# Conditioned layer-norm gated feed-forward block with quantised weights and activations

A Trainium2 kernel in raw Bass, and a series of changes to it. Each change is traced through the code, then its result is given.

The kernel handles `T` tiles through a conditioned down and up projection, a layer norm, a gated feed-forward block with quantised weights and activations, and a residual add. Its asserts and the four entries of `back` fix the sizes: `T` = 8, `KEEP` = 4, `HC` = 2, `IC` = 6, `NPAIR` = 3, `Q` = 4. Each engine runs its own program, and the engines meet only through counted semaphores such as `pair_ps`, `pair_sb`, `umax_ok` and `sig_ok`. The tensor engine fills pairs of PSUM banks, the scalar engine copies them into `gbuf` and `ubuf`, the vector engine takes maxima and products, the GPSIMD engine quantises, and the sync engine spills and reloads half of the up tiles. The four `uslot` places each hold two up tiles in turn, so `copy_up` at `n` = 12, 15, 18 and 21 waits on the spill and on the maxima of the slot's first tile.

## The inputs

The reference program's inputs, by name, type and shape:

~~~text
x: float32 [8, 512, 256]
itok_B_0_6: int32 [8]
L0_cond_down_w: float32 [8, 256, 128]
L0_cond_down_b: float32 [8, 128]
L0_cond_up_w: float32 [8, 128, 256]
L0_cond_up_b: float32 [8, 256]
L0_cond_ln_g: float32 [8, 256]
L0_cond_ln_b: float32 [8, 256]
L0_ffn_w_gate: float32 [768, 256]
L0_ffn_w_up: float32 [768, 256]
L0_ffn_w_down: float32 [256, 768]
~~~

## The kernel

This version passes the check below.

~~~python
from contextlib import ExitStack
import concourse.bass as bass
from concourse import mybir
P = 128
F32 = mybir.dt.float32
I16 = mybir.dt.int16
I32 = mybir.dt.int32
ALU = mybir.AluOpType
ACT = mybir.ActivationFunctionType
AX = mybir.AxisListType
BLOCK = 32
W_QMAX = 7.0
A_QMAX = 32767.0
TINY = 1e-12
LN_EPS = 1e-5
SIG_STEPS = 65536.0
INT_ROUND = 1.5 * 2.0 ** 23
def adaln_ffn_kernel(nc, x, profile, down_w, down_b, up_w, up_b, ln_g, ln_b, w_gate, w_up, w_down, out):
    T, S, H = x.shape
    NPROF, _, K = down_w.shape
    I = w_gate.shape[0]
    Q = S // P
    HC, IC = H // P, I // P
    NPAIR = IC // 2
    TE = HC * S
    TI = IC * S
    HALF = TI // 2
    WN = HC * I
    KEEP = T // 2
    UPS_BESIDE_GATE, UMAX_BESIDE_GATE, SPREAD_H_AT, HABS_BESIDE_UP = 16, 7, 17, 7
    ACT_BLOCKS = 3
    WARM = (7, 7, 8, 7, 14)
    assert S == 512 and K == P and IC % 2 == 0 and T % 4 == 0 and Q % 2 == 0
    x_t = x.rearrange("t (p q) h -> t p (q h)", q=Q)
    out_t = out.rearrange("t (p q) h -> t p (q h)", q=Q)
    spill = nc.dram_tensor("up_spill", [KEEP, P, TI], F32, kind="Internal").ap()
    with ExitStack() as ctx:
        def sb(name, shape, dt=F32):
            return ctx.enter_context(nc.sbuf_tensor(name, shape, dt))
        def sem(name):
            return ctx.enter_context(nc.semaphore(name))
        gbuf = sb("gbuf", [P, (T + 1) * TI])
        wgT = gbuf[:, 0:WN]
        CQ = T * TE
        UQ0 = CQ - HALF
        ubuf = sb("ubuf", [P, CQ + KEEP * TI])
        wuT = sb("wuT", [P, WN])
        wdT = sb("wdT", [P, WN])
        gint = sb("gint", [P, 2, HALF], I16)
        NPC = 1 + 2 * HC
        ids = sb("ids", [NPROF, T], I32)
        hot = sb("hot", [NPROF, T])
        prof_i = sb("prof_i", [NPROF, 1], I32)
        prof = sb("prof", [NPROF, 1])
        sc = sb("sc", [P, 32])
        mx = sb("mx", [P, 3 * T])
        mx2 = sb("mx2", [P, 2 * T + 1])
        top = sb("top", [P, T + 1])
        topi = sb("topi", [P, 1], I16)
        pm = sb("pm", [P, 2])
        row = sb("row", [1, 2])
        ones = sb("ones", [1, P])
        ident = sb("ident", [P, P])
        ps = ctx.enter_context(nc.psum_tensor("ps", [P, 8, 512], F32))
        h16 = gbuf[:, 0:T * TI].bitcast(I16)
        uq16 = ubuf[:, UQ0:UQ0 + T * HALF].bitcast(I16)
        def hq(t, half):
            return h16[:, bass.ds(2 * TI * t + HALF * half, HALF)]
        def habs(t):
            return h16[:, 2 * TI * t + TI:2 * TI * (t + 1)]
        def freed(t):
            return gbuf[:, TI * t + HALF:TI * (t + 1)]
        def gtile(t, half=None):
            o = TI * t + TI
            return gbuf[:, bass.ds(o, TI)] if half is None else gbuf[:, bass.ds(o + HALF * half, HALF)]
        def uslot(s):
            return ubuf[:, bass.ds(CQ + TI * s, TI)]
        at = [WN]
        def cut(buf, n):
            at[0] += n
            return buf[:, at[0] - n:at[0]]
        xs = [cut(gbuf, TE) for _ in range(T)]
        wd = [cut(gbuf, HC * K) for _ in range(T)]
        wu = [cut(gbuf, H) for _ in range(T)]
        bu = [cut(gbuf, H) for _ in range(T)]
        xT = [cut(gbuf, TE) for _ in range(2)]
        xb = [cut(gbuf, TE) for _ in range(2)]
        ys = [cut(gbuf, TE) for _ in range(2)]
        yn = [cut(gbuf, TE) for _ in range(2)]
        zT = [cut(gbuf, S) for _ in range(2)]
        prows = cut(gbuf, K + 2 * H)[0:NPROF, :]
        NB = WN // BLOCK
        wscale = cut(gbuf, 3 * 2 * NB).rearrange("p (m k n) -> p m k n", m=3, k=2)
        stats = cut(gbuf, 2 * Q * 6).rearrange("p (s q n) -> p s q n", s=2, q=Q)
        assert at[0] <= (T + 1) * TI
        at[0] = CQ
        wnat = [cut(ubuf, WN) for _ in range(3)]
        wdeq = [cut(ubuf, WN) for _ in range(3)]
        pcols = cut(ubuf, NPC * T).rearrange("p (n t) -> p n t", t=T)
        mv = cut(ubuf, 2 * Q * 2).rearrange("p (s q n) -> p s q n", s=2, q=Q)
        rstd, nmean, nmr = (cut(ubuf, 2 * Q).rearrange("p (s q) -> p s q", s=2) for _ in range(3))
        half_neg = cut(ubuf, Q)
        assert at[0] <= CQ + KEEP * TI
        assert HALF == WN
        turn16 = [wuT[:, :].bitcast(I16), gint[:, :, :].rearrange("p a n -> p (a n)")]
        oq32 = [ubuf[:, TI * s:TI * (s + 1)] for s in range(2)]
        xr = [freed(T - 4 + s)[:, 0:TE] for s in range(2)]
        ot = [freed(T - 2 + s)[:, 0:TE] for s in range(2)]
        assert 2 * TI <= UQ0 and TE <= HALF
        back = [[ubuf[:, 0:TI]], [ubuf[:, TI:2 * TI]], [freed(0), freed(1)], [freed(2), freed(3)]]
        assert T - KEEP == len(back)
        def pieces_of(t):
            if t >= KEEP:
                return back[t - KEEP]
            return [uslot(0)[:, HALF * h:HALF * (h + 1)] for h in range(2)] if t == 0 else [uslot(t)]
        ends = [sum(len(pieces_of(i)) for i in range(t + 1)) for t in range(T)]
        ids_in, prow_in = sem("ids_in"), sem("prow_in")
        x_in = [sem(f"x_in{t}") for t in range(T)]
        w_in = [sem(f"w_in{t}") for t in range(T)]
        wnat_in = [sem(f"wnat_in{m}") for m in range(3)]
        const_ok, hot_ok = sem("const_ok"), sem("hot_ok")
        pcol_ps, pcol_sb = sem("pcol_ps"), sem("pcol_sb")
        pow_ok, yn2_ok = sem("pow_ok"), sem("yn2_ok")
        xT_ps, xT_sb, z_ps, z_sb, y_ps, y_sb = (sem(n) for n in ("xT_ps", "xT_sb", "z_ps", "z_sb", "y_ps", "y_sb"))
        xb_ok, stat_ok, mv_ok, var_ok, rstd_ok, yn_ok = (sem(n) for n in ("xb_ok", "stat_ok", "mv_ok", "var_ok", "rstd_ok", "yn_ok"))
        c_ps, c_sb, cmax_ok = sem("c_ps"), sem("c_sb"), sem("cmax_ok")
        wamax_ok, wscale_ok, wwhole_ok, wint_ok, wdeq_ok, wT_ps, wT_sb = (
            sem(n) for n in ("wamax_ok", "wscale_ok", "wwhole_ok", "wint_ok", "wdeq_ok", "wT_ps", "wT_sb"))
        max_ok, maxT_ps, max_row, max_bc = (sem(n) for n in ("max_ok", "maxT_ps", "max_row", "max_bc"))
        calc = sem("calc")
        cround, cq_ok = sem("cround"), sem("cq_ok")
        pair_ps = sem("pair_ps")
        pair_sb = sem("pair_sb")
        gmax_ok, umax_ok = sem("gmax_ok"), sem("umax_ok")
        gtop_ok, top_ok, neg_ok = sem("gtop_ok"), sem("top_ok"), sem("neg_ok")
        kg_ok, kh_ok, ku_ok = sem("kg_ok"), sem("kh_ok"), sem("ku_ok")
        gint_ok, sig_ok, sigq_ok, h_ok = (sem(n) for n in ("gint_ok", "sig_ok", "sigq_ok", "h_ok"))
        spilled = sem("spilled")
        reload = [sem(f"reload{i}") for i in range(T - KEEP)]
        hq_ok, habs_ok, uq_ok, uabs_ok, omax_ok = (sem(n) for n in ("hq_ok", "habs_ok", "uq_ok", "uabs_ok", "omax_ok"))
        oq16_ok, oq32_ok, o_ps, o_sb = (sem(n) for n in ("oq16_ok", "oq32_ok", "o_ps", "o_sb"))
        xr_in = [sem(f"xr_in{s}") for s in range(2)]
        stored = [sem(f"stored{s}") for s in range(2)]
        turns = [[(1, wuT, 0, 8, 6)], [(1, wuT, 8, 12, 6), (2, wdT, 0, 4, 7)], [(2, wdT, 4, 12, 6)]]
        NTURN = len(turns)
        assert IC * HC == 12
        S_C, INV_C, S_G, K_G, S_U, K_U, S_H, K_H, S_HU, S_O, K_O, S_GS, NS_G, TMP = range(14)
        def col(k):
            return sc[:, k:k + 1]
        ctx.enter_context(nc.allow_non_contiguous_dma(reason="rows of biases"))
        block = ctx.enter_context(nc.Block())
        @block.sync
        def _(sp):
            sp.dma_start(xs[0], x_t[0]).then_inc(x_in[0], 16)
            sp.dma_start(ids[:, :], profile.rearrange("(a t) -> a t", a=1).to_broadcast([NPROF, T])).then_inc(ids_in, 16)
            sp.dma_start(prows[:, 0:K], down_b).then_inc(prow_in, 16)
            sp.dma_start(prows[:, K:K + H], ln_g).then_inc(prow_in, 16)
            sp.dma_start(prows[:, K + H:K + 2 * H], ln_b).then_inc(prow_in, 16)
            sp.wait_ge(ids_in, 16)
            for t in range(T):
                r = sp.value_load(ids[0:1, t:t + 1], min_val=0, max_val=NPROF - 1)
                sp.dma_start(wd[t].rearrange("p (c k) -> p c k", c=HC),
                             down_w[bass.ds(r, 1), :, :].rearrange("a (c p) k -> p (a c) k", p=P)).then_inc(w_in[t], 16)
                sp.dma_start(wu[t], up_w[bass.ds(r, 1), :, :].rearrange("a k h -> k (a h)")).then_inc(w_in[t], 16)
                sp.dma_start(bu[t], up_b[bass.ds(r, 1), :].to_broadcast([P, H])).then_inc(w_in[t], 16)
                if t + 1 < T:
                    sp.dma_start(xs[t + 1], x_t[t + 1]).then_inc(x_in[t + 1], 16)
                for m, (after, w) in enumerate(((0, w_gate), (T - 2, w_up), (T - 1, w_down))):
                    if t == after:
                        sp.dma_start(wnat[m].rearrange("p (c k) -> p c k", k=w.shape[1]),
                                     w.rearrange("(c p) k -> p c k", p=P)).then_inc(wnat_in[m], 16)
            for n in range(KEEP):
                sp.wait_ge(pair_sb, 3 + NPAIR * (T + 1 + n))
                sp.dma_start(spill[n], uslot(n)).then_inc(spilled, 16)
                sp.wait_ge(spilled, 16 * n + 16)
            sp.wait_ge(pair_ps, 2 * T * NPAIR)
            for i, places in enumerate(back):
                if len(places) > 1:
                    sp.wait_ge(omax_ok, ends[2 * (i - 1) - 1])
                for k, place in enumerate(places):
                    n = TI // len(places)
                    sp.dma_start(place, spill[i][:, n * k:n * (k + 1)]).then_inc(reload[i], 16)
            sp.wait_ge(omax_ok, ends[T - 3])
            for s in range(2):
                sp.dma_start(xr[s], x_t[s]).then_inc(xr_in[s], 16)
            with sp.Fori(0, T // 2 - 1) as k:
                for s in range(2):
                    sp.wait_ge(o_sb, 2 * k + s + 1)
                    sp.wait_ge(omax_ok, ends[T - 1])
                    sp.dma_start(out_t[bass.ds(2 * k + s, 1)].rearrange("a p n -> p (a n)"), ot[s]).then_inc(stored[s], 16)
                    sp.dma_start(xr[s], x_t[bass.ds(2 * k + 2 + s, 1)].rearrange("a p n -> p (a n)")).then_inc(xr_in[s], 16)
            sp.wait_ge(o_sb, T - 1)
            sp.dma_start(out_t[T - 2], ot[0]).then_inc(stored[0], 16)
            for h in range(2):
                sp.wait_ge(o_sb, T + h)
                sp.dma_start(out_t[T - 1][:, S * h:S * (h + 1)], ot[1][:, S * h:S * (h + 1)]).then_inc(stored[1], 16)
            sp.wait_ge(stored[0], 16 * (T // 2))
            sp.wait_ge(stored[1], 16 * (T // 2 + 1))
        @block.gpsimd
        def _(pool):
            pool.memset(ones[:, :], 1.0).then_inc(const_ok, 1)
            pool.memset(ident[:, :], 0.0).then_inc(const_ok, 1)
            pool.wait_ge(const_ok, 2)
            pool.affine_select(out=ident[:, :], in_=ident[:, :], compare_op=ALU.not_equal, fill=1.0, base=0,
                               pattern=[[-1, P]], channel_multiplier=1).then_inc(const_ok, 1)
            pool.memset(half_neg[:, :], -0.5).then_inc(const_ok, 1)
            pool.iota(prof_i[:, :], pattern=[[0, 1]], base=0, channel_multiplier=1).then_inc(const_ok, 1)
            def add_bias(t):
                pool.wait_ge(x_in[t], 16)
                pool.wait_ge(w_in[t], 48)
                if t >= 2:
                    pool.wait_ge(y_sb, t - 1)
                pool.tensor_tensor(xb[t % 2].rearrange("p (q h) -> p q h", q=Q),
                                   xs[t].rearrange("p (q h) -> p q h", q=Q),
                                   bu[t].rearrange("p (a h) -> p a h", a=1).to_broadcast([P, Q, H]),
                                   ALU.add).then_inc(xb_ok, 1)
            def quantise_weight(m):
                pool.wait_ge(wscale_ok, m + 1)
                wide, fine = (v.rearrange("p (n b) -> p n b", b=BLOCK) for v in (wnat[m], wdeq[m]))
                s, inv = (wscale[:, m, k, :].rearrange("p (n a) -> p n a", a=1).to_broadcast([P, NB, BLOCK]) for k in (0, 1))
                pool.tensor_tensor(fine, wide, inv, ALU.mult).then_inc(wint_ok, 1)
                pool.wait_ge(wint_ok, 3 * m - 2)
                pool.tensor_scalar(wdeq[m], wdeq[m], 1.0, INT_ROUND, ALU.mult, ALU.add).then_inc(wint_ok, 1)
                pool.wait_ge(wint_ok, 3 * m - 1)
                pool.tensor_scalar(wdeq[m], wdeq[m], -INT_ROUND, 1.0, ALU.add, ALU.mult).then_inc(wint_ok, 1)
                pool.wait_ge(wint_ok, 3 * m)
                pool.tensor_tensor(fine, fine, s, ALU.mult).then_inc(wdeq_ok, 1)
            add_bias(0)
            add_bias(1)
            for t in range(T):
                pool.wait_ge(var_ok, t + 1)
                pool.tensor_tensor(rstd[:, t % 2, :], rstd[:, t % 2, :], half_neg[:, :], ALU.pow).then_inc(pow_ok, 1)
                pool.wait_ge(pow_ok, t + 1)
                pool.tensor_tensor(nmr[:, t % 2, :], nmean[:, t % 2, :], rstd[:, t % 2, :], ALU.mult).then_inc(rstd_ok, 1)
                if t + 2 < T:
                    add_bias(t + 2)
            quantise_weight(1)
            quantise_weight(2)
            pool.wait_ge(kg_ok, 1)
            for g in range(2 * T):
                if g >= 2:
                    pool.wait_ge(h_ok, g - 1)
                pool.tensor_scalar(gint[:, g % 2, :], gtile(g // 2, g % 2), col(K_G), -1.0, ALU.mult, ALU.mult)\
                    .then_inc(gint_ok, 1)
            pool.wait_ge(top_ok, 1)
            pool.tensor_scalar(topi[:, :], top[:, T:T + 1], col(K_G), -1.0, ALU.mult, ALU.mult).then_inc(gint_ok, 1)
            pool.wait_ge(kh_ok, 1)
            for t in range(T):
                if t:
                    pool.wait_ge(hq_ok, t)
                    pool.wait_ge(habs_ok, t)
                pool.tensor_scalar(h16[:, 2 * TI * t:2 * TI * t + TI], gtile(t), col(K_H), -1.0, ALU.mult, ALU.mult)\
                    .then_inc(hq_ok, 1)
            pool.wait_ge(ku_ok, 1)
            done = 0
            for t in range(T):
                if t >= KEEP:
                    pool.wait_ge(reload[t - KEEP], 16 * len(back[t - KEEP]))
                if t:
                    pool.wait_ge(uq_ok, done)
                    pool.wait_ge(uabs_ok, done)
                at_ = 0
                for src in pieces_of(t):
                    n = src.shape[1]
                    pool.tensor_scalar(uq16[:, TI * t + at_:TI * t + at_ + n], src, col(K_U), 1.0, ALU.mult, ALU.mult)\
                        .then_inc(uq_ok, 1)
                    at_ += n
                    done += 1
        @block.scalar
        def _(act):
            def copy_xT(t):
                act.wait_ge(xT_ps, t + 1)
                if t >= 2:
                    act.wait_ge(z_ps, t - 1)
                act.activation(xT[t % 2], ps[:, 0:HC, :], ACT.Copy).then_inc(xT_sb, 1)
            def relu_z(t):
                act.wait_ge(z_ps, t + 1)
                if t >= 2:
                    act.wait_ge(y_ps, t - 1)
                act.activation(zT[t % 2], ps[:, 2, :], ACT.Relu, bias=pcols[:, 0, t:t + 1]).then_inc(z_sb, 1)
            def scale_c(t):
                act.wait_ge(c_ps, t + 1)
                for c in range(HC):
                    act.activation(ubuf[:, TE * t + S * c:TE * t + S * (c + 1)], ps[:, 5 + c, :], ACT.Identity,
                                   scale=pcols[:, 1 + c, t:t + 1], bias=pcols[:, 1 + HC + c, t:t + 1]).then_inc(c_sb, 1)
            copy_xT(0)
            act.wait_ge(pcol_ps, 1)
            act.activation(pcols[:, :, :], ps[:, 7, 0:NPC * T].rearrange("p (n t) -> p n t", t=T), ACT.Copy).then_inc(pcol_sb, 1)
            act.wait_ge(pcol_sb, 1)
            def normalise(t, blocks):
                act.wait_ge(rstd_ok, t + 1)
                if t >= 2:
                    act.wait_ge(c_ps, t - 1)
                for q in blocks:
                    ins = act.activation(yn[t % 2][:, H * q:H * (q + 1)], ys[t % 2][:, H * q:H * (q + 1)], ACT.Identity,
                                         scale=rstd[:, t % 2, q:q + 1], bias=nmr[:, t % 2, q:q + 1])
                ins.then_inc(yn_ok, 1)
            for t in range(T):
                relu_z(t)
                if t >= 2:
                    scale_c(t - 2)
                if t + 1 < T:
                    copy_xT(t + 1)
                if t >= 1:
                    normalise(t - 1, range(ACT_BLOCKS))
            scale_c(T - 2)
            normalise(T - 1, range(Q // 2))
            scale_c(T - 1)
            def copy_weights(r):
                act.wait_ge(wT_ps, r + 2)
                for _, wT, lo, hi, bank in turns[r]:
                    banks = (hi - lo) // 4
                    act.activation(wT[:, P * lo:P * hi], ps[:, bank:bank + banks, :].rearrange("p b n -> p (b n)"),
                                   ACT.Copy).then_inc(wT_sb, 1)
            def copy_gate(t):
                for q in range(NPAIR):
                    act.wait_ge(pair_ps, NPAIR * t + q + 1)
                    act.wait_ge(max_bc, 1)
                    act.activation(gbuf[:, bass.ds(TI + TI * t + 2 * S * q, 2 * S)], ps[:, 2 * q:2 * q + 2, :],
                                   ACT.Copy).then_inc(pair_sb, 1)
            act.wait_ge(wT_ps, 1)
            for b in range(NPAIR):
                act.activation(wgT[:, 4 * P * b:4 * P * (b + 1)], ps[:, b, :], ACT.Copy).then_inc(pair_sb, 1)
            with act.Fori(0, T - NTURN) as t:
                copy_gate(t)
            for r in range(NTURN):
                copy_weights(r)
                copy_gate(T - NTURN + r)
            def copy_up(n):
                k, q = n // NPAIR, n % NPAIR
                act.wait_ge(pair_ps, NPAIR * T + n + 1)
                if k >= KEEP and q == 0:
                    act.wait_ge(spilled, 16 * (k - KEEP + 1))
                    act.wait_ge(umax_ok, NPAIR * (k - KEEP + 1))
                o = CQ + TI * (k % KEEP) + 2 * S * q
                act.activation(ubuf[:, o:o + 2 * S], ps[:, 2 * q:2 * q + 2, :], ACT.Copy).then_inc(pair_sb, 1)
            def gate_sigmoid(g):
                act.wait_ge(gint_ok, g + 1)
                if g == 0:
                    act.wait_ge(neg_ok, 1)
                if g == 2 * T - 2:
                    act.wait_ge(gtop_ok, T)
                act.activation(gtile(g // 2, g % 2), gint[:, g % 2, :], ACT.Sigmoid, scale=col(NS_G)).then_inc(sig_ok, 1)
            def abs_h(t):
                if t == 0:
                    act.wait_ge(kh_ok, 1)
                else:
                    act.wait_ge(hq_ok, t)
                    act.wait_ge(habs_ok, t)
                act.activation(habs(t), gtile(t), ACT.Abs, scale=col(K_H)).then_inc(habs_ok, 1)
            ups = 0
            for g in range(2 * T):
                while ups < (g + 1) * UPS_BESIDE_GATE // (2 * T):
                    copy_up(ups)
                    ups += 1
                gate_sigmoid(g)
            act.wait_ge(gint_ok, 2 * T + 1)
            act.activation(top[:, T:T + 1], topi[:, :], ACT.Sigmoid, scale=col(NS_G)).then_inc(sig_ok, 1)
            heads = 0
            while ups < T * NPAIR:
                copy_up(ups)
                ups += 1
                if T * NPAIR - HABS_BESIDE_UP <= ups < T * NPAIR:
                    abs_h(heads)
                    heads += 1
            act.wait_ge(ku_ok, 1)
            for t in range(T):
                if t >= KEEP:
                    act.wait_ge(reload[t - KEEP], 16 * len(back[t - KEEP]))
                if t >= 2:
                    act.wait_ge(omax_ok, ends[t - 2])
                at_ = 0
                for src in pieces_of(t):
                    n = src.shape[1]
                    act.activation(turn16[t % 2][:, at_:at_ + n], src, ACT.Abs, scale=col(K_U)).then_inc(uabs_ok, 1)
                    at_ += n
                if t >= 1 and heads < T:
                    abs_h(heads)
                    heads += 1
            def widen(k, s):
                o, i = (v.rearrange("p (j n) -> p j n", j=IC) for v in (oq32[s], turn16[s]))
                for q in range(Q):
                    act.wait_ge(oq16_ok, 2 * Q * k + Q * s + q + 1)
                    act.activation(o[:, :, P * q:P * (q + 1)], i[:, :, P * q:P * (q + 1)], ACT.Copy).then_inc(oq32_ok, 1)
            for s in range(2):
                widen(0, s)
            with act.Fori(1, T // 2) as k:
                for s in range(2):
                    act.wait_ge(o_ps, 4 * k + 2 * s - 2)
                    widen(k, s)
        @block.vector
        def _(dve):
            count = [0]
            def small(ins):
                count[0] += 1
                ins.then_inc(calc, 1)
                dve.wait_ge(calc, count[0])
            def reduce_abs(o, i):
                return dve.tensor_reduce(o, i, AX.X, ALU.max, apply_absolute_value=True)
            rounds = [0]
            def global_max(sources):
                rounds[0] += 1
                for k, s in enumerate(sources):
                    small(dve.reduce_max(pm[:, k:k + 1], s, AX.X))
                dve.sem_inc(max_ok, 1)
                dve.wait_ge(maxT_ps, rounds[0])
                n = len(sources)
                dve.tensor_reduce(row[:, 0:n], ps[0:1, 7, 0:n * P].rearrange("a (n p) -> a n p", p=P), AX.X,
                                  ALU.max).then_inc(max_row, 1)
                dve.wait_ge(max_bc, rounds[0])
                return [ps[:, 7, 256 + k:257 + k] for k in range(n)]
            def scale_factor(maximum, unit, s_, k_, last=None):
                small(dve.tensor_scalar(col(TMP), maximum, col(unit), 1.0 / A_QMAX, ALU.mult, ALU.mult))
                small(dve.tensor_scalar(col(s_), col(TMP), TINY, None, ALU.max))
                small(dve.reciprocal(col(TMP), col(s_)))
                ins = dve.tensor_scalar(col(k_), col(TMP), col(unit), None, ALU.mult)
                if last is None:
                    small(ins)
                else:
                    ins.then_inc(last, 1)
            dve.wait_ge(const_ok, 5)
            dve.wait_ge(ids_in, 16)
            small(dve.tensor_copy(prof[:, :], prof_i[:, :]))
            dve.tensor_scalar(hot[:, :], ids[:, :], prof[:, 0:1], None, ALU.is_equal).then_inc(hot_ok, 1)
            def weight_scales(m):
                dve.wait_ge(wnat_in[m], 16)
                reduce_abs(wscale[:, m, 1, :], wnat[m].rearrange("p (n b) -> p n b", b=BLOCK)).then_inc(wamax_ok, 1)
                dve.wait_ge(wamax_ok, m + 1)
                small(dve.tensor_scalar(wscale[:, m, 0, :], wscale[:, m, 1, :], 1.0 / W_QMAX, TINY, ALU.mult, ALU.max))
                dve.reciprocal(wscale[:, m, 1, :], wscale[:, m, 0, :]).then_inc(wscale_ok, 1)
            def gate_weights(step):
                wide, whole, fine = (v.rearrange("p (n b) -> p n b", b=BLOCK) for v in (wnat[0], gint[:, 0, :], wdeq[0]))
                ws, winv = (wscale[:, 0, k, :].rearrange("p (n a) -> p n a", a=1).to_broadcast([P, NB, BLOCK]) for k in (0, 1))
                if step == 0:
                    weight_scales(0)
                if step == 1:
                    dve.wait_ge(wscale_ok, 1)
                    dve.tensor_tensor(whole, wide, winv, ALU.mult).then_inc(wwhole_ok, 1)
                if step == 2:
                    dve.wait_ge(wwhole_ok, 1)
                    dve.tensor_tensor(fine, whole, ws, ALU.mult).then_inc(wdeq_ok, 1)
            def normalise(t, blocks):
                s = t % 2
                dve.wait_ge(rstd_ok, t + 1)
                if t >= 2:
                    dve.wait_ge(c_ps, t - 1)
                for q in blocks:
                    ins = dve.tensor_scalar(yn[s][:, H * q:H * (q + 1)], ys[s][:, H * q:H * (q + 1)],
                                            mv[:, s, q, 0:1], rstd[:, s, q:q + 1], ALU.subtract, ALU.mult)
                ins.then_inc(yn2_ok, 1)
            def take_cmax(t):
                dve.wait_ge(c_sb, HC * (t + 1))
                reduce_abs(mx[:, t:t + 1], ubuf[:, TE * t:TE * (t + 1)]).then_inc(cmax_ok, 1)
            for t in range(T):
                s = t % 2
                dve.wait_ge(y_ps, t + 1)
                dve.wait_ge(xb_ok, t + 1)
                if t >= 2:
                    dve.wait_ge(yn_ok, t - 1)
                    dve.wait_ge(yn2_ok, t - 1)
                dve.tensor_tensor(ys[s], ps[:, 3:5, :].rearrange("p a n -> p (a n)"), xb[s], ALU.add).then_inc(y_sb, 1)
                dve.wait_ge(y_sb, t + 1)
                for q in range(Q):
                    dve.bn_stats(stats[:, s, q, :], ys[s][:, H * q:H * (q + 1)]).then_inc(stat_ok, 1)
                for q in range(Q):
                    dve.wait_ge(stat_ok, Q * t + q + 1)
                    ins = dve.bn_aggr(mv[:, s, q, :], stats[:, s, q, :])
                ins.then_inc(mv_ok, 1)
                dve.wait_ge(mv_ok, t + 1)
                dve.tensor_scalar(nmean[:, s, :], mv[:, s, :, 0], -1.0, None, ALU.mult)
                dve.tensor_scalar(rstd[:, s, :], mv[:, s, :, 1], LN_EPS, None, ALU.add).then_inc(var_ok, 1)
                gate_weights(t)
                if t >= 3:
                    take_cmax(t - 3)
                if t < T - 1:
                    normalise(t, range(ACT_BLOCKS, Q))
            normalise(T - 1, range(Q // 2, Q))
            for t in range(T - 3, T - 1):
                take_cmax(t)
            for c in range(HC):
                dve.wait_ge(c_sb, HC * (T - 1) + c + 1)
                reduce_abs(mx[:, T - 1 + c:T + c], ubuf[:, TE * (T - 1) + S * c:TE * (T - 1) + S * (c + 1)])\
                    .then_inc(cmax_ok, 1)
            dve.wait_ge(cmax_ok, T - 1 + HC)
            cmax, = global_max([mx[:, 0:T - 1 + HC]])
            small(dve.tensor_scalar(col(S_C), cmax, 1.0 / A_QMAX, TINY, ALU.mult, ALU.max))
            small(dve.reciprocal(col(INV_C), col(S_C)))
            with dve.Fori(0, T) as t:
                ct = ubuf[:, bass.ds(TE * t, TE)]
                dve.tensor_scalar(ct, ct, col(INV_C), INT_ROUND, ALU.mult, ALU.add).then_inc(cround, 1)
                dve.wait_ge(cround, t + 1)
                dve.tensor_scalar(ct, ct, INT_ROUND, None, ALU.subtract).then_inc(cq_ok, 1)
            for m in (1, 2):
                weight_scales(m)
            def take_gmax(t):
                for q in range(NPAIR):
                    dve.wait_ge(pair_sb, 3 + NPAIR * t + q + 1)
                    reduce_abs(mx[:, bass.ds(NPAIR * t + q, 1)],
                               gbuf[:, bass.ds(TI + TI * t + 2 * S * q, 2 * S)]).then_inc(gmax_ok, 1)
            def take_top(t):
                dve.reduce_max(top[:, bass.ds(t, 1)], gtile(t), AX.X).then_inc(gtop_ok, 1)
            with dve.Fori(0, T - 1) as t:
                take_gmax(t)
                take_top(t)
            take_gmax(T - 1)
            dve.wait_ge(gmax_ok, NPAIR * T)
            gmax, = global_max([mx[:, 0:NPAIR * T]])
            scale_factor(gmax, S_C, S_G, K_G, kg_ok)
            dve.tensor_scalar(col(NS_G), col(S_G), -1.0, None, ALU.mult).then_inc(neg_ok, 1)
            take_top(T - 1)
            dve.wait_ge(gtop_ok, T)
            dve.reduce_max(top[:, T:T + 1], top[:, 0:T], AX.X).then_inc(top_ok, 1)
            def take_umax(n):
                k, q = n // NPAIR, n % NPAIR
                dve.wait_ge(pair_sb, 3 + NPAIR * T + n + 1)
                o = CQ + TI * (k % KEEP) + 2 * S * q
                reduce_abs(mx[:, n:n + 1], ubuf[:, o:o + 2 * S]).then_inc(umax_ok, 1)
            taken = 0
            for g in range(2 * T):
                gt = gtile(g // 2, g % 2)
                dve.wait_ge(sig_ok, g + 1)
                dve.tensor_scalar(gt.bitcast(I32), gt, SIG_STEPS, SIG_STEPS - 1.0, ALU.mult, ALU.min).then_inc(sigq_ok, 1)
                dve.wait_ge(sigq_ok, g + 1)
                dve.tensor_tensor_reduce(out=gt, in0=gt.bitcast(I32), in1=gint[:, g % 2, :], scale=1.0, scalar=0.0,
                                         op0=ALU.mult, op1=ALU.max, accum_out=mx2[:, g:g + 1]).then_inc(h_ok, 1)
                while taken < (g + 1) * UMAX_BESIDE_GATE // (2 * T):
                    take_umax(taken)
                    taken += 1
            dve.wait_ge(sig_ok, 2 * T + 1)
            small(dve.tensor_scalar(top[:, 0:1].bitcast(I32), top[:, T:T + 1], SIG_STEPS, SIG_STEPS - 1.0, ALU.mult, ALU.min))
            small(dve.scalar_tensor_tensor(mx2[:, 2 * T:2 * T + 1], top[:, 0:1].bitcast(I32), -1.0, topi[:, :],
                                           ALU.mult, ALU.mult))
            small(dve.tensor_scalar(col(S_GS), col(S_G), 1.0 / SIG_STEPS, None, ALU.mult))
            dve.wait_ge(h_ok, 2 * T)
            hmax, = global_max([mx2[:, 0:2 * T + 1]])
            scale_factor(hmax, S_GS, S_H, K_H, kh_ok)
            for n in range(taken, NPAIR * T):
                take_umax(n)
            dve.wait_ge(umax_ok, NPAIR * T)
            umax, = global_max([mx[:, 0:NPAIR * T]])
            scale_factor(umax, S_C, S_U, K_U, ku_ok)
            for t in range(T):
                at_ = 0
                for k, src in enumerate(pieces_of(t)):
                    done, n = ends[t] - len(pieces_of(t)) + k, src.shape[1]
                    dve.wait_ge(habs_ok, t + 1)
                    dve.wait_ge(uabs_ok, done + 1)
                    if done:
                        dve.wait_ge(omax_ok, done)
                    dve.tensor_tensor_reduce(out=ps[:, 0:IC, :].rearrange("p b n -> p (b n)")[:, 0:n],
                                             in0=habs(t)[:, at_:at_ + n], in1=turn16[t % 2][:, at_:at_ + n],
                                             scale=1.0, scalar=0.0, op0=ALU.mult, op1=ALU.max,
                                             accum_out=mx2[:, done:done + 1]).then_inc(omax_ok, 1)
                    at_ += n
            dve.wait_ge(omax_ok, ends[T - 1])
            small(dve.tensor_scalar(col(S_HU), col(S_H), col(S_U), None, ALU.mult))
            omax, = global_max([mx2[:, 0:ends[T - 1]]])
            scale_factor(omax, S_HU, S_O, K_O)
            def round_product(t, s):
                a, b = h16[:, bass.ds(2 * TI * t, TI)], uq16[:, bass.ds(TI * t, TI)]
                for q in range(Q):
                    o, i, j = (v.rearrange("p (j n) -> p j n", j=IC)[:, :, P * q:P * (q + 1)] for v in (turn16[s], a, b))
                    dve.scalar_tensor_tensor(o, i, col(K_O), j, ALU.mult, ALU.mult).then_inc(oq16_ok, 1)
            def add_residual(k, s, wait_stored=True):
                t = 2 * k + s
                dve.wait_ge(o_ps, 2 * t + 2)
                dve.wait_ge(xr_in[s], 16 * k + 16)
                if wait_stored:
                    dve.wait_ge(stored[s], 16 * k)
                dve.scalar_tensor_tensor(ot[s], ps[:, 2 * s:2 * s + 2, :].rearrange("p a n -> p (a n)"), col(S_O),
                                         xr[s], ALU.mult, ALU.add).then_inc(o_sb, 1)
            dve.wait_ge(hq_ok, T)
            dve.wait_ge(uq_ok, ends[T - 1])
            for s in range(2):
                round_product(s, s)
            for s in range(2):
                dve.wait_ge(oq32_ok, Q * (s + 1))
                round_product(2 + s, s)
                add_residual(0, s, wait_stored=False)
            with dve.Fori(1, T // 2 - 1) as k:
                for s in range(2):
                    dve.wait_ge(oq32_ok, 2 * Q * k + Q * (s + 1))
                    round_product(2 * k + 2 + s, s)
                    add_residual(k, s)
            add_residual(T // 2 - 1, 0)
            for h in range(2):
                dve.wait_ge(o_ps, 2 * T - 1 + h)
                dve.wait_ge(xr_in[1], 16 * (T // 2))
                dve.wait_ge(stored[1], 16 * (T // 2 - 1))
                dve.scalar_tensor_tensor(ot[1][:, S * h:S * (h + 1)], ps[:, 2 + h, :], col(S_O), xr[1][:, S * h:S * (h + 1)],
                                         ALU.mult, ALU.add).then_inc(o_sb, 1)
        @block.tensor
        def _(pe):
            def keep_clock(n, bank=6):
                for k in range(n):
                    pe.matmul(ps[:, bank, 0:P], ident[:, :], ident[:, :], start=k == 0, stop=k == n - 1)
            pe.wait_ge(const_ok, 5)
            keep_clock(WARM[0])
            def transpose_x(t):
                pe.wait_ge(x_in[t], 16)
                if t >= 1:
                    pe.wait_ge(xT_sb, t)
                for c in range(HC):
                    for q in range(Q):
                        ins = pe.transpose(ps[:, c, P * q:P * (q + 1)], xs[t][:, H * q + P * c:H * q + P * (c + 1)], ident[:, :])
                ins.then_inc(xT_ps, 1)
            def project_down(t):
                pe.wait_ge(w_in[t], 48)
                pe.wait_ge(xT_sb, t + 1)
                if t >= 1:
                    pe.wait_ge(z_sb, t)
                for c in range(HC):
                    ins = pe.matmul(ps[:, 2, :], wd[t][:, K * c:K * (c + 1)], xT[t % 2][:, S * c:S * (c + 1)],
                                    start=c == 0, stop=c == HC - 1)
                ins.then_inc(z_ps, 1)
            def project_up(t):
                pe.wait_ge(z_sb, t + 1)
                if t >= 1:
                    pe.wait_ge(y_sb, t)
                for q in range(Q):
                    ins = pe.matmul(ps[:, 3 + q // 2, H * (q % 2):H * (q % 2 + 1)], zT[t % 2][:, P * q:P * (q + 1)],
                                    wu[t], start=True, stop=True)
                ins.then_inc(y_ps, 1)
            def transpose_y(t):
                pe.wait_ge(yn_ok, t + 1)
                pe.wait_ge(yn2_ok, t + 1)
                if t >= 1:
                    pe.wait_ge(c_sb, HC * t)
                for c in range(HC):
                    for q in range(Q):
                        ins = pe.transpose(ps[:, 5 + c, P * q:P * (q + 1)], yn[t % 2][:, H * q + P * c:H * q + P * (c + 1)], ident[:, :])
                ins.then_inc(c_ps, 1)
            transpose_x(0)
            pe.wait_ge(prow_in, 48)
            pe.wait_ge(hot_ok, 1)
            for n in range(NPC):
                ins = pe.matmul(ps[:, 7, T * n:T * (n + 1)], prows[:, P * n:P * (n + 1)], hot[:, :], start=True, stop=True)
            ins.then_inc(pcol_ps, 1)
            for t in range(T):
                project_down(t)
                if t >= 2:
                    transpose_y(t - 2)
                if t + 1 < T:
                    transpose_x(t + 1)
                project_up(t)
            transpose_y(T - 2)
            def turn_weight(m, lo, hi, bank):
                pe.wait_ge(wdeq_ok, m + 1)
                for n in range(lo, hi):
                    if m < 2:
                        c, j = n // IC, n % IC
                        src = wdeq[m][:, H * j + P * c:H * j + P * (c + 1)]
                    else:
                        j, c = n // HC, n % HC
                        src = wdeq[m][:, I * c + P * j:I * c + P * (j + 1)]
                    ins = pe.transpose(ps[:, bank + (n - lo) // 4, P * ((n - lo) % 4):P * ((n - lo) % 4 + 1)], src, ident[:, :])
                return ins
            turn_weight(0, 0, IC * HC, 0).then_inc(wT_ps, 1)
            keep_clock(WARM[1], bank=7)
            transpose_y(T - 1)
            rounds = [0]
            def spread_max(n):
                rounds[0] += 1
                pe.wait_ge(max_ok, rounds[0])
                for k in range(n):
                    ins = pe.transpose(ps[0:1, 7, P * k:P * (k + 1)], pm[:, k:k + 1], ident[:, :])
                ins.then_inc(maxT_ps, 1)
                pe.wait_ge(max_row, rounds[0])
                pe.matmul(ps[:, 7, 256:256 + n], ones[:, :], row[:, 0:n], start=True, stop=True).then_inc(max_bc, 1)
            spread_max(1)
            keep_clock(WARM[2])
            pe.wait_ge(pair_sb, 3)
            def project(wT, position, counted, pairs=range(NPAIR)):
                for q in pairs:
                    pe.wait_ge(pair_sb, NPAIR * counted + q + 1)
                    for j in (2 * q, 2 * q + 1):
                        for c in range(HC):
                            ins = pe.matmul(ps[:, j, :], wT[:, I * c + P * j:I * c + P * (j + 1)],
                                            ubuf[:, bass.ds(TE * position + S * c, S)], start=c == 0, stop=c == HC - 1)
                    ins.then_inc(pair_ps, 1)
            with pe.Fori(0, T - NTURN) as t:
                pe.wait_ge(cq_ok, t + 1)
                project(wgT, t, t)
            copied = 0
            for r in range(NTURN):
                if r:
                    pe.wait_ge(wT_sb, copied)
                for m, _, lo, hi, bank in turns[r]:
                    ins = turn_weight(m, lo, hi, bank)
                    copied += 1
                ins.then_inc(wT_ps, 1)
                pe.wait_ge(cq_ok, T - NTURN + r + 1)
                project(wgT, T - NTURN + r, T - NTURN + r)
            pe.wait_ge(wT_sb, copied)
            project(wuT, KEEP, T, range(1))
            spread_max(1)
            project(wuT, KEEP, T, range(1, NPAIR))
            with pe.Fori(1, KEEP) as n:
                project(wuT, KEEP + n, T + n)
            at_h, some = divmod(SPREAD_H_AT - NPAIR * KEEP, NPAIR)
            with pe.Fori(0, at_h) as n:
                project(wuT, n, T + KEEP + n)
            project(wuT, at_h, T + KEEP + at_h, range(some))
            spread_max(1)
            project(wuT, at_h, T + KEEP + at_h, range(some, NPAIR))
            with pe.Fori(at_h + 1, KEEP) as n:
                project(wuT, n, T + KEEP + n)
            spread_max(1)
            pe.wait_ge(omax_ok, ends[T - 2])
            keep_clock(WARM[3])
            spread_max(1)
            keep_clock(WARM[4])
            def project_out(k, s):
                for q in range(Q):
                    pe.wait_ge(oq32_ok, 2 * Q * k + Q * s + q + 1)
                    for j in range(IC):
                        ins = pe.matmul(ps[:, 2 * s + q // 2, H * (q % 2):H * (q % 2 + 1)],
                                        oq32[s][:, S * j + P * q:S * j + P * (q + 1)],
                                        wdT[:, H * j:H * (j + 1)], start=j == 0, stop=j == IC - 1)
                    if q % 2:
                        ins.then_inc(o_ps, 1)
            pe.wait_ge(pair_sb, 3 + 2 * T * NPAIR)
            for s in range(2):
                project_out(0, s)
            with pe.Fori(1, T // 2) as k:
                for s in range(2):
                    pe.wait_ge(o_sb, 2 * k + s - 1)
                    project_out(k, s)
_INS = ["x", "itok_B_0_6", "L0_cond_down_w", "L0_cond_down_b", "L0_cond_up_w", "L0_cond_up_b", "L0_cond_ln_g",
        "L0_cond_ln_b", "L0_ffn_w_gate", "L0_ffn_w_up", "L0_ffn_w_down"]
def kernel(**inputs):
    import numpy as np
    import concourse.bacc as bacc
    from concourse import mybir as mb
    from concourse.bass_utils import run_bass_kernel_spmd
    nc = bacc.Bacc("TRN2", target_bir_lowering=False, num_devices=1)
    arrays, args = {}, []
    for name in _INS:
        a = np.ascontiguousarray(inputs[name])
        arrays[f"in_{name}"] = a
        args.append(nc.dram_tensor(f"in_{name}", a.shape, mb.dt.from_np(a.dtype), kind="ExternalInput").ap())
    shape = inputs["x"].shape
    args.append(nc.dram_tensor("out_0", shape, mb.dt.float32, kind="ExternalOutput").ap())
    adaln_ffn_kernel(nc, *args)
    r = run_bass_kernel_spmd(nc, [arrays], core_ids=[0])
    return r.results[0]["out_0"]
~~~

## The check

Each version is built for the chip and then run in the instruction-level simulator with its race detector on. The run must end, and the outputs must be finite and agree with the reference within bounds. A version can fail by a data race (a PSUM bank conflict among them), a semaphore race, a deadlock, NaN or inf, wrong values, a read of memory that it has not written, or a refusal by the build. The simulator fills memory that was never written with NaN and refuses most reads of bytes that still belong to an earlier tile.

## Change 1, to the kernel above

~~~diff
--- before.py
+++ after.py
@@ -27,7 +27,8 @@
     HALF = TI // 2
     WN = HC * I
     KEEP = T // 2
-    UPS_BESIDE_GATE, UMAX_BESIDE_GATE, SPREAD_H_AT, HABS_BESIDE_UP = 16, 7, 17, 7
+    UPS_BESIDE_GATE, UMAX_BESIDE_GATE, SPREAD_H_AT, HABS_BESIDE_UP = 14, 3, 17, 8
+    TOP_AT = 4
     ACT_BLOCKS = 3
     WARM = (7, 7, 8, 7, 14)
     assert S == 512 and K == P and IC % 2 == 0 and T % 4 == 0 and Q % 2 == 0
@@ -132,7 +133,7 @@
         pair_ps = sem("pair_ps")
         pair_sb = sem("pair_sb")
         gmax_ok, umax_ok = sem("gmax_ok"), sem("umax_ok")
-        gtop_ok, top_ok, neg_ok = sem("gtop_ok"), sem("top_ok"), sem("neg_ok")
+        gtop_ok, top_ok, topi_ok, topsig_ok, neg_ok = (sem(n) for n in ("gtop_ok", "top_ok", "topi_ok", "topsig_ok", "neg_ok"))
         kg_ok, kh_ok, ku_ok = sem("kg_ok"), sem("kh_ok"), sem("ku_ok")
         gint_ok, sig_ok, sigq_ok, h_ok = (sem(n) for n in ("gint_ok", "sig_ok", "sigq_ok", "h_ok"))
         spilled = sem("spilled")
@@ -242,8 +243,9 @@
                     pool.wait_ge(h_ok, g - 1)
                 pool.tensor_scalar(gint[:, g % 2, :], gtile(g // 2, g % 2), col(K_G), -1.0, ALU.mult, ALU.mult)\
                     .then_inc(gint_ok, 1)
-            pool.wait_ge(top_ok, 1)
-            pool.tensor_scalar(topi[:, :], top[:, T:T + 1], col(K_G), -1.0, ALU.mult, ALU.mult).then_inc(gint_ok, 1)
+                if g == TOP_AT:
+                    pool.wait_ge(top_ok, 1)
+                    pool.tensor_scalar(topi[:, :], top[:, T:T + 1], col(K_G), -1.0, ALU.mult, ALU.mult).then_inc(topi_ok, 1)
             pool.wait_ge(kh_ok, 1)
             for t in range(T):
                 if t:
@@ -354,8 +356,9 @@
                     copy_up(ups)
                     ups += 1
                 gate_sigmoid(g)
-            act.wait_ge(gint_ok, 2 * T + 1)
-            act.activation(top[:, T:T + 1], topi[:, :], ACT.Sigmoid, scale=col(NS_G)).then_inc(sig_ok, 1)
+                if g == TOP_AT:
+                    act.wait_ge(topi_ok, 1)
+                    act.activation(top[:, T:T + 1], topi[:, :], ACT.Sigmoid, scale=col(NS_G)).then_inc(topsig_ok, 1)
             heads = 0
             while ups < T * NPAIR:
                 copy_up(ups)
@@ -523,14 +526,15 @@
                 dve.wait_ge(sigq_ok, g + 1)
                 dve.tensor_tensor_reduce(out=gt, in0=gt.bitcast(I32), in1=gint[:, g % 2, :], scale=1.0, scalar=0.0,
                                          op0=ALU.mult, op1=ALU.max, accum_out=mx2[:, g:g + 1]).then_inc(h_ok, 1)
-                while taken < (g + 1) * UMAX_BESIDE_GATE // (2 * T):
+                while taken < g * UMAX_BESIDE_GATE // (2 * T - 1):
                     take_umax(taken)
                     taken += 1
-            dve.wait_ge(sig_ok, 2 * T + 1)
-            small(dve.tensor_scalar(top[:, 0:1].bitcast(I32), top[:, T:T + 1], SIG_STEPS, SIG_STEPS - 1.0, ALU.mult, ALU.min))
-            small(dve.scalar_tensor_tensor(mx2[:, 2 * T:2 * T + 1], top[:, 0:1].bitcast(I32), -1.0, topi[:, :],
-                                           ALU.mult, ALU.mult))
-            small(dve.tensor_scalar(col(S_GS), col(S_G), 1.0 / SIG_STEPS, None, ALU.mult))
+                if g == TOP_AT:
+                    dve.wait_ge(topsig_ok, 1)
+                    small(dve.tensor_scalar(top[:, 0:1].bitcast(I32), top[:, T:T + 1], SIG_STEPS, SIG_STEPS - 1.0, ALU.mult, ALU.min))
+                    small(dve.scalar_tensor_tensor(mx2[:, 2 * T:2 * T + 1], top[:, 0:1].bitcast(I32), -1.0, topi[:, :],
+                                                   ALU.mult, ALU.mult))
+                    small(dve.tensor_scalar(col(S_GS), col(S_G), 1.0 / SIG_STEPS, None, ALU.mult))
             dve.wait_ge(h_ok, 2 * T)
             hmax, = global_max([mx2[:, 0:2 * T + 1]])
             scale_factor(hmax, S_GS, S_H, K_H, kh_ok)
~~~

The peak gate value's quantisation, sigmoid and product move into iteration `TOP_AT` of the gate loops, with semaphores `topi_ok` and `topsig_ok`, and the interleaving constants and `take_umax` pacing change. Two things are to be checked: whether `umax_ok` can reach `NPAIR` without any sigmoid issued after `copy_up(NPAIR * KEEP)`, and whether every access to `top` and `topi` stays ordered by `top_ok`, `topi_ok` and `topsig_ok`.

At `n` = 12 `copy_up` waits for `umax_ok` to reach `NPAIR * (k - KEEP + 1)`, which is 3. The scalar loop issues that copy when `(g + 1) * 14 // 16` first reaches 13, at `g` = 14, ahead of `gate_sigmoid(14)`. The vector engine's `taken` follows `g * 3 // 15`, so its first three `take_umax` calls come after the products of `g` = 5, 10 and 15. The third therefore needs sigmoids 14 and 15.

`top_ok` precedes the GPSIMD read of `top[:, T:T + 1]`, `topi_ok` precedes the scalar read of `topi` and the rewrite of that column, and `topsig_ok` precedes the vector reads. All of it lies within `g` = 4, so this place holds.

The circle closes at the first place. After `g` = 13 `umax_ok` is 2, and the vector engine waits for `sig_ok` to reach 15. That increment belongs to `gate_sigmoid(14)`, behind `copy_up(12)` in a queue that the Trainium skill's page "PSUM — Partial Sum Buffer" calls strict FIFO. `copy_up(12)` waits for the third maximum, which the vector engine issues only after `g` = 15.

Verdict: it deadlocks.

Result: the version deadlocked.

~~~text
DeadlockException: Deadlock detected!
simulate(): machine quiescent with 52 timeline(s) still parked — deadlock:
  core 0 I-1282: parked on SemWait { wait: SyncWait { sync_type: semaphore, id: 169, ant_name: Some("sig_ok"), wait_mode: sem_ge_imm, wait_value: Some(15), wait_reg: None }, receive_overhead_ns: 7 }
  core 0 I-1284: parked on DeviceAcquire { device: Engine { engine: DVE, component: WAIT_STAGE }, role: OTHER, parts: DeviceParts { mask: 65535, mode: 0 } }
  core 0 I-1286: parked on DeviceAcquire { device: Engine { engine: DVE, component: WAIT_STAGE }, role: OTHER, parts: DeviceParts { mask: 65535, mode: 0 } }
  core 0 I-1288: parked on DeviceAcquire { device: Engine { engine: DVE, component: WAIT_STAGE }, role: OTHER, parts: DeviceParts { mask: 65535, mode: 0 } }
[cut]
~~~

## Change 2, to the kernel above

This one passes the check and is taken as given; a later change starts from it.

~~~diff
--- before.py
+++ after.py
@@ -27,7 +27,8 @@
     HALF = TI // 2
     WN = HC * I
     KEEP = T // 2
-    UPS_BESIDE_GATE, UMAX_BESIDE_GATE, SPREAD_H_AT, HABS_BESIDE_UP = 16, 7, 17, 7
+    UPS_BESIDE_GATE, UMAX_BESIDE_GATE, SPREAD_H_AT, HABS_BESIDE_UP = 14, 4, 18, 6
+    TOP_AT = 4
     ACT_BLOCKS = 3
     WARM = (7, 7, 8, 7, 14)
     assert S == 512 and K == P and IC % 2 == 0 and T % 4 == 0 and Q % 2 == 0
@@ -132,7 +133,7 @@
         pair_ps = sem("pair_ps")
         pair_sb = sem("pair_sb")
         gmax_ok, umax_ok = sem("gmax_ok"), sem("umax_ok")
-        gtop_ok, top_ok, neg_ok = sem("gtop_ok"), sem("top_ok"), sem("neg_ok")
+        gtop_ok, top_ok, topi_ok, topsig_ok, neg_ok = (sem(n) for n in ("gtop_ok", "top_ok", "topi_ok", "topsig_ok", "neg_ok"))
         kg_ok, kh_ok, ku_ok = sem("kg_ok"), sem("kh_ok"), sem("ku_ok")
         gint_ok, sig_ok, sigq_ok, h_ok = (sem(n) for n in ("gint_ok", "sig_ok", "sigq_ok", "h_ok"))
         spilled = sem("spilled")
@@ -242,8 +243,9 @@
                     pool.wait_ge(h_ok, g - 1)
                 pool.tensor_scalar(gint[:, g % 2, :], gtile(g // 2, g % 2), col(K_G), -1.0, ALU.mult, ALU.mult)\
                     .then_inc(gint_ok, 1)
-            pool.wait_ge(top_ok, 1)
-            pool.tensor_scalar(topi[:, :], top[:, T:T + 1], col(K_G), -1.0, ALU.mult, ALU.mult).then_inc(gint_ok, 1)
+                if g == TOP_AT:
+                    pool.wait_ge(top_ok, 1)
+                    pool.tensor_scalar(topi[:, :], top[:, T:T + 1], col(K_G), -1.0, ALU.mult, ALU.mult).then_inc(topi_ok, 1)
             pool.wait_ge(kh_ok, 1)
             for t in range(T):
                 if t:
@@ -354,8 +356,9 @@
                     copy_up(ups)
                     ups += 1
                 gate_sigmoid(g)
-            act.wait_ge(gint_ok, 2 * T + 1)
-            act.activation(top[:, T:T + 1], topi[:, :], ACT.Sigmoid, scale=col(NS_G)).then_inc(sig_ok, 1)
+                if g == TOP_AT:
+                    act.wait_ge(topi_ok, 1)
+                    act.activation(top[:, T:T + 1], topi[:, :], ACT.Sigmoid, scale=col(NS_G)).then_inc(topsig_ok, 1)
             heads = 0
             while ups < T * NPAIR:
                 copy_up(ups)
@@ -523,14 +526,15 @@
                 dve.wait_ge(sigq_ok, g + 1)
                 dve.tensor_tensor_reduce(out=gt, in0=gt.bitcast(I32), in1=gint[:, g % 2, :], scale=1.0, scalar=0.0,
                                          op0=ALU.mult, op1=ALU.max, accum_out=mx2[:, g:g + 1]).then_inc(h_ok, 1)
-                while taken < (g + 1) * UMAX_BESIDE_GATE // (2 * T):
+                while taken < g * UMAX_BESIDE_GATE // (2 * T - 1):
                     take_umax(taken)
                     taken += 1
-            dve.wait_ge(sig_ok, 2 * T + 1)
-            small(dve.tensor_scalar(top[:, 0:1].bitcast(I32), top[:, T:T + 1], SIG_STEPS, SIG_STEPS - 1.0, ALU.mult, ALU.min))
-            small(dve.scalar_tensor_tensor(mx2[:, 2 * T:2 * T + 1], top[:, 0:1].bitcast(I32), -1.0, topi[:, :],
-                                           ALU.mult, ALU.mult))
-            small(dve.tensor_scalar(col(S_GS), col(S_G), 1.0 / SIG_STEPS, None, ALU.mult))
+                if g == TOP_AT:
+                    dve.wait_ge(topsig_ok, 1)
+                    small(dve.tensor_scalar(top[:, 0:1].bitcast(I32), top[:, T:T + 1], SIG_STEPS, SIG_STEPS - 1.0, ALU.mult, ALU.min))
+                    small(dve.scalar_tensor_tensor(mx2[:, 2 * T:2 * T + 1], top[:, 0:1].bitcast(I32), -1.0, topi[:, :],
+                                                   ALU.mult, ALU.mult))
+                    small(dve.tensor_scalar(col(S_GS), col(S_G), 1.0 / SIG_STEPS, None, ALU.mult))
             dve.wait_ge(h_ok, 2 * T)
             hmax, = global_max([mx2[:, 0:2 * T + 1]])
             scale_factor(hmax, S_GS, S_H, K_H, kh_ok)
~~~

## Change 3, on top of change 2

~~~diff
--- before.py
+++ after.py
@@ -27,7 +27,7 @@
     HALF = TI // 2
     WN = HC * I
     KEEP = T // 2
-    UPS_BESIDE_GATE, UMAX_BESIDE_GATE, SPREAD_H_AT, HABS_BESIDE_UP = 14, 4, 18, 6
+    UPS_BESIDE_GATE, UMAX_BESIDE_GATE, SPREAD_H_AT, HABS_BESIDE_UP = 15, 5, 17, 7
     TOP_AT = 4
     ACT_BLOCKS = 3
     WARM = (7, 7, 8, 7, 14)
~~~

Four interleaving constants change, so that more up copies and maxima run beside the gate loop, and the H maximum and `abs_h` calls move by one pair. Two things are to be checked: whether `umax_ok` reaches `NPAIR` without any sigmoid issued after `copy_up(NPAIR * KEEP)`, and whether the `spread_max` after 17 up pairs needs only copies made before the scalar engine blocks on `umax_ok` or `kh_ok`.

`copy_up(12)` is issued when `(g + 1) * 15 // 16` first reaches 13, at `g` = 13 and ahead of `gate_sigmoid(13)`, and it waits for `umax_ok` at 3. The vector engine's `taken` follows `g * 5 // 15`, so `take_umax` 0, 1 and 2 come after `g` = 3, 6 and 9. The third needs `sig_ok` at 10 and `copy_up(2)`, which the scalar engine issues at `g` = 9 and `g` = 3. Nothing behind `copy_up(12)` is needed.

The gate loop ends with copies 0 to 14 issued and five maxima taken. `copy_up(15)` waits for `umax_ok` at 6, and `abs_h(0)`, placed where `ups` is 17, waits for `kh_ok`; both follow the H maximum. On the tensor engine `divmod(17 - 12, 3)` is (1, 2), so `spread_max(1)` follows pairs 12 to 16. Pair 16 waits for `pair_sb` at 3 × 13 + 1 + 1 = 41, which is 27 earlier copies and 14 up copies, ending with `copy_up(13)`.

That copy is issued at `g` = 14. The round completes, `kh_ok` rises, `take_umax(5)` brings `umax_ok` to 6, and both scalar waits are met.

Verdict: it passes the check.

Result: the version passed the check.

## Change 4, to the kernel above

~~~diff
--- before.py
+++ after.py
@@ -467,22 +467,20 @@
                     ins = dve.bn_aggr(mv[:, s, q, :], stats[:, s, q, :])
                 ins.then_inc(mv_ok, 1)
                 dve.wait_ge(mv_ok, t + 1)
-                dve.tensor_scalar(nmean[:, s, :], mv[:, s, :, 0], -1.0, None, ALU.mult)
                 dve.tensor_scalar(rstd[:, s, :], mv[:, s, :, 1], LN_EPS, None, ALU.add).then_inc(var_ok, 1)
-                gate_weights(t)
-                if t >= 3:
-                    take_cmax(t - 3)
-                if t < T - 1:
-                    normalise(t, range(ACT_BLOCKS, Q))
-            normalise(T - 1, range(Q // 2, Q))
-            for t in range(T - 3, T - 1):
+                if t >= 2:
+                    take_cmax(t - 2)
+                dve.wait_ge(rstd_ok, t + 1)
+                if t >= 2:
+                    dve.wait_ge(c_ps, t - 1)
+                for q in range(Q):
+                    ins = dve.tensor_scalar(yn[s][:, H * q:H * (q + 1)], ys[s][:, H * q:H * (q + 1)],
+                                            mv[:, s, q, 0:1], rstd[:, s, q:q + 1], ALU.subtract, ALU.mult)
+                ins.then_inc(yn_ok, 1)
+            for t in range(T - 2, T):
                 take_cmax(t)
-            for c in range(HC):
-                dve.wait_ge(c_sb, HC * (T - 1) + c + 1)
-                reduce_abs(mx[:, T - 1 + c:T + c], ubuf[:, TE * (T - 1) + S * c:TE * (T - 1) + S * (c + 1)])\
-                    .then_inc(cmax_ok, 1)
-            dve.wait_ge(cmax_ok, T - 1 + HC)
-            cmax, = global_max([mx[:, 0:T - 1 + HC]])
+            dve.wait_ge(cmax_ok, T)
+            cmax, = global_max([mx[:, 0:T]])
             small(dve.tensor_scalar(col(S_C), cmax, 1.0 / A_QMAX, TINY, ALU.mult, ALU.max))
             small(dve.reciprocal(col(INV_C), col(S_C)))
             with dve.Fori(0, T) as t:
@@ -539,42 +537,39 @@
             dve.wait_ge(umax_ok, NPAIR * T)
             umax, = global_max([mx[:, 0:NPAIR * T]])
             scale_factor(umax, S_C, S_U, K_U, ku_ok)
-            for t in range(T):
-                at_ = 0
-                for k, src in enumerate(pieces_of(t)):
-                    done, n = ends[t] - len(pieces_of(t)) + k, src.shape[1]
-                    dve.wait_ge(habs_ok, t + 1)
-                    dve.wait_ge(uabs_ok, done + 1)
-                    if done:
-                        dve.wait_ge(omax_ok, done)
-                    dve.tensor_tensor_reduce(out=ps[:, 0:IC, :].rearrange("p b n -> p (b n)")[:, 0:n],
-                                             in0=habs(t)[:, at_:at_ + n], in1=turn16[t % 2][:, at_:at_ + n],
-                                             scale=1.0, scalar=0.0, op0=ALU.mult, op1=ALU.max,
-                                             accum_out=mx2[:, done:done + 1]).then_inc(omax_ok, 1)
-                    at_ += n
-            dve.wait_ge(omax_ok, ends[T - 1])
+            pieces = 0
+            for t in range(T):
+                pieces += 1 if t < KEEP else len(back[t - KEEP])
+                dve.wait_ge(habs_ok, t + 1)
+                dve.wait_ge(uabs_ok, pieces)
+                if t >= 1:
+                    dve.wait_ge(omax_ok, t)
+                dve.tensor_tensor_reduce(out=ps[:, 0:IC, :].rearrange("p b n -> p (b n)"), in0=habs(t), in1=turn16[t % 2],
+                                         scale=1.0, scalar=0.0, op0=ALU.mult, op1=ALU.max,
+                                         accum_out=mx2[:, t:t + 1]).then_inc(omax_ok, 1)
+            dve.wait_ge(omax_ok, T)
             small(dve.tensor_scalar(col(S_HU), col(S_H), col(S_U), None, ALU.mult))
-            omax, = global_max([mx2[:, 0:ends[T - 1]]])
+            omax, = global_max([mx2[:, 0:T]])
             scale_factor(omax, S_HU, S_O, K_O)
             def round_product(t, s):
-                a, b = h16[:, bass.ds(2 * TI * t, TI)], uq16[:, bass.ds(TI * t, TI)]
-                for q in range(Q):
-                    o, i, j = (v.rearrange("p (j n) -> p j n", j=IC)[:, :, P * q:P * (q + 1)] for v in (turn16[s], a, b))
-                    dve.scalar_tensor_tensor(o, i, col(K_O), j, ALU.mult, ALU.mult).then_inc(oq16_ok, 1)
+                for h in range(2):
+                    dve.scalar_tensor_tensor(turn16[s][:, HALF * h:HALF * (h + 1)], hq(t, h), col(K_O),
+                                             uq16[:, bass.ds(TI * t + HALF * h, HALF)], ALU.mult, ALU.mult)\
+                       .then_inc(oq16_ok, 1)
             def add_residual(k, s, wait_stored=True):
                 t = 2 * k + s
-                dve.wait_ge(o_ps, 2 * t + 2)
+                dve.wait_ge(o_ps, t + 1)
                 dve.wait_ge(xr_in[s], 16 * k + 16)
                 if wait_stored:
                     dve.wait_ge(stored[s], 16 * k)
                 dve.scalar_tensor_tensor(ot[s], ps[:, 2 * s:2 * s + 2, :].rearrange("p a n -> p (a n)"), col(S_O),
                                          xr[s], ALU.mult, ALU.add).then_inc(o_sb, 1)
             dve.wait_ge(hq_ok, T)
-            dve.wait_ge(uq_ok, ends[T - 1])
+            dve.wait_ge(uq_ok, pieces)
             for s in range(2):
                 round_product(s, s)
             for s in range(2):
-                dve.wait_ge(oq32_ok, Q * (s + 1))
+                dve.wait_ge(oq32_ok, 2 * s + 2)
                 round_product(2 + s, s)
                 add_residual(0, s, wait_stored=False)
             with dve.Fori(1, T // 2 - 1) as k:
~~~

The vector engine normalises every block itself, signalling `yn_ok`, without `nmean` or `gate_weights`, and takes the C and output maxima per tile and `round_product` in halves. Two things are to be checked: whether `yn2_ok` reaches the counts that `transpose_y` and the vector engine await, and whether every value that the GPSIMD engine reads from `nmean` to form `nmr` has been written.

The removed `normalise` calls of the vector engine ran the only line that raised `yn2_ok`; their replacement raises `yn_ok`. The waits remain: `dve.wait_ge(yn2_ok, t - 1)` from `t` = 2, and `pe.wait_ge(yn2_ok, t + 1)` in `transpose_y`, first called in the tensor engine's trip `t` = 2. `yn2_ok` stays at 0, so neither wait can be met. That fault lies two tiles into the loop.

`nmean` is a cut of `ubuf`, and its one writer was the removed `dve.tensor_scalar(nmean[:, s, :], ...)`. The GPSIMD engine's loop is unchanged. At `t` = 0 it waits for `var_ok` at 1, which the vector engine raises with its write of `rstd`, runs the power, and then multiplies `nmean[:, t % 2, :]` by `rstd` into `nmr`. No line has written those bytes of `ubuf` by then.

This read comes first because the same instruction raises `rstd_ok`, which the vector engine awaits before it normalises tile 0, far from `t` = 2. A chip would be harmed too: the scalar engine takes `nmr` as the bias of its normalisation.

Verdict: it reads memory that it has not written, or goes out of bounds.

Result: the version read memory that it had not written, or went out of bounds.

~~~text
RuntimeError: Attempt to read data for sbuf tensor ubuf (id: 7) accessed memory that's uninitialized
~~~
